# A change to a kernel

A Trainium2 kernel in Tile for eight cores. Each change is traced through the code before it is run; then its result is given, and at the end why.

## The inputs

From the reference program:

~~~python
kernel_name = 'mk_xattn_seq_d1_seqx_r4_1e631f'
~~~

The reference program's inputs, by name, type and shape, before any split over the cores:

~~~text
x: bfloat16 [32, 256, 256]
ctx_768: bfloat16 [32, 256, 192]
L0_xattn_ln1_g: bfloat16 [256]
L0_xattn_ln1_b: bfloat16 [256]
L0_xattn_ln2_g: bfloat16 [256]
L0_xattn_ln2_b: bfloat16 [256]
L0_xattn_ln3_g: bfloat16 [256]
L0_xattn_ln3_b: bfloat16 [256]
L0_xattn_sa_wq: bfloat16 [256, 1024]
L0_xattn_sa_wk: bfloat16 [256, 1024]
L0_xattn_sa_wv: bfloat16 [256, 1024]
L0_xattn_sa_wo: bfloat16 [1024, 256]
L0_xattn_sa_bo: bfloat16 [256]
L0_xattn_ca_wq: bfloat16 [256, 1024]
L0_xattn_ca_wk: bfloat16 [192, 1024]
L0_xattn_ca_wv: bfloat16 [192, 1024]
L0_xattn_ca_wo: bfloat16 [1024, 256]
L0_xattn_ca_bo: bfloat16 [256]
L0_xattn_ff_w1: bfloat16 [256, 2048]
L0_xattn_ff_b1: bfloat16 [2048]
L0_xattn_ff_w2: bfloat16 [1024, 256]
L0_xattn_ff_b2: bfloat16 [256]
~~~

## The kernel

This version passes the check below.

~~~python
import concourse.bass as bass
import concourse.tile as tile
from concourse import mybir
from concourse.masks import make_identity
BF = mybir.dt.bfloat16
F32 = mybir.dt.float32
ACTF = mybir.ActivationFunctionType
OP = mybir.AluOpType
ET = mybir.EngineType
NB = 4
LO, HI = 1e-20, 1e20
P = 128
GROUPS = [list(range(8))]
def input_shard_spec():
    s = (("core_a", "core_b", "hbm"), None, None)
    return {"x": s, "ctx_768": s}
def kernel(tc, ins, outs):
    nc = tc.nc
    I = {k.replace("L0_xattn_", ""): v for k, v in ins.items()}
    out = outs[0]
    V, A, T, G = nc.vector, nc.scalar, nc.tensor, nc.gpsimd
    out_v = out[:, :, :].rearrange("(r b) (p i) d -> b p r (i d)", b=NB, i=2)
    from contextlib import ExitStack
    with ExitStack() as es:
        const = es.enter_context(tc.sbuf_pool(name="const", bufs=1))
        work = es.enter_context(tc.sbuf_pool(name="work", bufs=2))
        ptp = es.enter_context(tc.sbuf_pool(name="ptp", bufs=4))
        keep = es.enter_context(tc.sbuf_pool(name="keep", bufs=NB))
        ps_s = es.enter_context(tc.psum_pool(name="ps_s", bufs=2))
        ps_o = es.enter_context(tc.psum_pool(name="ps_o", bufs=1))
        ps_m = es.enter_context(tc.psum_pool(name="ps_m", bufs=3))
        xin = const.tile([P, NB, 2, 256], BF, name="xin")
        cin = const.tile([P, NB, 2, 256], BF, name="cin")
        x_v = I["x"][:, :, :].rearrange("b (p i) d -> p b (i d)", i=2)
        c_v = I["ctx_768"][:, :, :].rearrange("b (p i) d -> p b i d", i=2)
        def load_x(a, z):
            nc.sync.dma_start(out=xin[:, a:z].rearrange("p b i d -> p b (i d)"), in_=x_v[:, a:z])
        def wload(name, kp, eng):
            w = I[name]
            K, N = w.shape
            t = const.tile([kp, K // kp, N], BF, name="w_" + name)
            eng.dma_start(out=t[:], in_=w[:, :].rearrange("(k p) n -> p k n", p=kp))
            return t
        def wload_ctx(name, eng):
            w = I[name]
            t = const.tile([P, 2, 1024], BF, name="w_" + name)
            eng.dma_start(out=t[:, 0, :], in_=w[0:128, :])
            eng.dma_start(out=t[0:64, 1, :], in_=w[128:192, :])
            return t
        vec1 = const.tile([4, P], BF, name="vec1")
        vec2 = const.tile([24, P], BF, name="vec2")
        ident = const.tile([P, P], BF, name="ident")
        make_identity(nc, ident[:])
        mhalf = const.tile([P, 2], F32, name="mhalf")
        G.memset(mhalf[:], -0.5)
        warm = const.tile([P, 2], F32, name="warm")
        def load_vec(dst, nm, eng=A):
            eng.dma_start(out=dst, in_=I[nm][:].rearrange("(k p) -> k p", p=P))
        def load_c(a, z):
            for b in range(a, z):
                nc.sync.dma_start(out=cin[:, b, :, 0:192], in_=c_v[:, b])
        load_x(0, 1)
        load_c(0, 1)
        load_vec(vec1[0:2, :], "ln1_g")
        load_vec(vec1[2:4, :], "ln1_b")
        A.activation(warm[:], mhalf[:], ACTF.Exp)
        cwk = wload_ctx("ca_wk", nc.sync)
        wq = const.tile([P, 2, 1024], BF, name="w_sa_wq")
        wk = const.tile([P, 2, 1024], BF, name="w_sa_wk")
        for lo, hi in ((0, 256), (256, 1024)):
            if lo:
                cwv = wload_ctx("ca_wv", nc.sync)
            for t, nm in ((wq, "sa_wq"), (wk, "sa_wk")):
                nc.sync.dma_start(out=t[:, :, lo:hi], in_=I[nm][:, lo:hi].rearrange("(k p) n -> p k n", p=P))
        wv = wload("sa_wv", P, nc.sync)
        load_x(1, 2)
        load_x(2, 4)
        load_c(1, 4)
        bob = {}
        def load_bias(nm, eng=nc.sync):
            t = const.tile([P, 256], BF, name="b_" + nm)
            eng.dma_start(out=t[:], in_=I[nm][:].partition_broadcast(P))
            bob[nm] = t
        load_bias("sa_bo", A)
        wo = wload("sa_wo", P, nc.sync)
        load_vec(vec2[0:2, :], "ln2_g", nc.sync)
        load_vec(vec2[2:4, :], "ln2_b", nc.sync)
        cwq = wload("ca_wq", P, nc.sync)
        load_bias("ca_bo")
        cwo = wload("ca_wo", P, nc.sync)
        load_vec(vec2[4:6, :], "ln3_g", nc.sync)
        load_vec(vec2[6:8, :], "ln3_b", nc.sync)
        load_vec(vec2[8:24, :], "ff_b1", nc.sync)
        load_bias("ff_b2")
        w1 = wload("ff_w1", P, nc.sync)
        w2 = wload("ff_w2", P, nc.sync)
        cols1 = const.tile([P, 4], F32, name="cols1")
        cols2 = const.tile([P, 24], F32, name="cols2")
        vaug = {}
        for w in ("s", "c"):
            for n in range(2):
                t = const.tile([P, 2, 16, 65], BF, name=f"vaug{w}{n}")
                vaug[w, n] = t
        cTt = []
        for n in range(2):
            t = const.tile([P, 2, 2, P], BF, name=f"cT{n}")
            cTt.append(t)
        rz = const.tile([P, 2, NB, 4, 2, 4], F32, name="rz")
        every = [const.tile([P, 8, 512 + 16 * b], BF, name=f"every{b}") for b in range(2)]
        flag = const.tile([1, 1], mybir.dt.int32, name="flag")
        red = const.tile([P, 2], F32, name="red")
        redb = const.tile([P, 1], BF, name="redb")
        tm = {}
        class St(dict):
            def __init__(self, b):
                self.b = b
            def __setitem__(self, k, v):
                tm[self.b, k] = clk.pe
                dict.__setitem__(self, k, v)
        def aged(b, key, dt):
            return lambda: (b, key) in tm and clk.pe - tm[b, key] >= dt
        S = [St(b) for b in range(NB)]
        def vec_cols(dst, src, n):
            pv = ps_m.tile([P, 24], BF, name="pm")
            T.transpose(pv[:, :n], src[:], ident[:n, :n])
            V.tensor_copy(dst[:], pv[:, :n])
        class Clock:
            def __init__(self):
                self.pe = self.a = self.v = 0.0
            def act(self, c):
                self.a = max(self.a, self.pe) + c
            def dve(self, c):
                self.v = max(self.v, self.pe) + c
            def mm(self, units):
                self.pe += units * 0.262
        clk = Clock()
        def ln_stats(x):
            st = work.tile([P, 2, 6], F32, name="st", bufs=4)
            mv = work.tile([P, 2, 2], F32, name="mv", bufs=4)
            for i in range(2):
                V.bn_stats(st[:, i, :], x[:, i, :])
            for i in range(2):
                V.bn_aggr(mv[:, i, :], st[:, i, :])
            clk.dve(1.0)
            rs = work.tile([P, 2], F32, name="rs", bufs=4)
            G.tensor_scalar_add(rs[:], mv[:, :, 1], 1e-5)
            G.tensor_tensor(rs[:], rs[:], mhalf[:], op=OP.pow)
            return x, mv, rs
        def ln_apply(x, mv, rs, name, eng=V):
            if eng is V:
                clk.dve(0.66)
            xn = keep.tile([P, 2, 256], BF, name=name)
            for i in range(2):
                eng.tensor_scalar(xn[:, i, :], x[:, i, :], mv[:, i, 0:1], rs[:, i : i + 1], op0=OP.subtract, op1=OP.mult)
            return xn
        def ln_T(xn, c, gi, tag, acts=()):
            pt = ps_m.tile([P, 2, 256], BF, name="pm")
            for k in range(2):
                for i in range(2):
                    T.transpose(pt[:, k, i * P : (i + 1) * P], xn[:, i, k * P : (k + 1) * P], ident[:])
            clk.dve(0.33 * (2 - len(acts)))
            clk.act(0.36 * len(acts))
            hT = work.tile([P, 2, 256], BF, name="hT" + tag[:3])
            for k in range(2):
                if k in acts:
                    A.activation(hT[:, k, :], pt[:, k, :], ACTF.Identity, bias=c[:, gi + 2 + k : gi + 3 + k], scale=c[:, gi + k : gi + k + 1])
                else:
                    V.tensor_scalar(hT[:, k, :], pt[:, k, :], c[:, gi + k : gi + k + 1], c[:, gi + 2 + k : gi + 3 + k], op0=OP.mult, op1=OP.add)
            return hT
        def evac(eng, o, i):
            fa = max(clk.a, clk.pe) + 0.478
            fv = max(clk.v, clk.pe) + 0.598
            if fa <= fv:
                clk.a = fa
                A.copy(o, i)
            else:
                clk.v = fv
                V.tensor_copy(o, i)
        def add_bias(x, bias, name, nb):
            t = keep.tile([P, 2, 256], F32, name=name, bufs=nb)
            for i in range(2):
                G.tensor_tensor(t[:, i, :], x[:, i, :], bias[:], op=OP.add)
            return t
        def halves(src, t):
            return t[:].rearrange("p i k t -> p k i t") if src == "cT" else t[:].rearrange("p k (i t) -> p k i t", i=2)
        def c_projT(b, key, src, w, kp, c, eng):
            def f():
                hT = halves(src, S[b][src])
                ps = ps_m.tile([P, 2, 256], F32, name="pm")
                for j in range(2):
                    m = 2 * c + j
                    for k in range(2):
                        T.matmul(ps[:, j, :].rearrange("p (i t) -> p i t", i=2), lhsT=w[:, k, m * P : (m + 1) * P], rhs=hT[:, k], start=k == 0, stop=k == 1)
                t = work.tile([P, 2, 256], BF, name=f"{key}{c}")
                evac(eng, t[:], ps[:])
                S[b][key, c] = t
            return (2, f, aged(b, src, 4.0 if src == "cT" and b else 1.2))
        def c_projV(b, a, src, w, kp, i, n, eng):
            def f():
                hT = halves(src, S[b][src])
                t = vaug[a, b % 2]
                ps = ps_m.tile([P, 8, 64], F32, name="pm")
                for k in range(2):
                    T.matmul(ps[:].rearrange("p a b -> p (a b)"), lhsT=hT[:, k, i], rhs=w[:, k, n * 512 : (n + 1) * 512], start=k == 0, stop=k == 1)
                evac(eng, t[:, i, n * 8 : (n + 1) * 8, 0:64], ps[:])
            return (2, f, aged(b, src, 4.0 if src == "cT" and b else 1.2))
        def c_ln1(b):
            def f():
                x = xin[:, b]
                S[b]["st1"] = ln_stats(x)
                if b:
                    S[b]["xb0"] = add_bias(x, bob["sa_bo"], "xb0", 4)
            return (0, f, lambda: True)
        def c_st(b, n):
            def f():
                S[b][f"st{n}"] = ln_stats(S[b][f"yst{n}"])
            return (0, f, aged(b, f"yst{n}", 0.3))
        def c_xn(b, n, eng=V):
            def f():
                S[b][f"xn{n}"] = ln_apply(*S[b][f"st{n}"], f"xn{n}", eng)
            return (0, f, aged(b, f"st{n}", 2.0))
        def c_lnT(b, src, dst, c, gi, acts=()):
            def f():
                S[b][dst] = ln_T(S[b][src], c, gi, dst, acts)
            return (1.2, f, aged(b, src, 1.2))
        def dma_T(dst, src):
            nc.sync.dma_start_transpose(out=dst.rearrange("p i k t -> p (i k) t"), in_=src.rearrange("p i d -> p (i d)"))
        def c_ctxD(b):
            def f():
                dma_T(cTt[b % 2][:], cin[:, b])
                S[b]["cT"] = cTt[b % 2]
            return (0, f, lambda: True)
        def c_xnD(b, n):
            def f():
                xn = ln_apply(*S[b][f"st{n}"], f"xn{n}")
                t = work.tile([P, 2, 2, P], BF, name="xnT")
                dma_T(t[:], xn[:])
                S[b][f"xT{n}"] = t
            return (0, f, aged(b, f"st{n}", 2.0))
        def c_lnD(b, n, dst, c, gi):
            def f():
                t = S[b][f"xT{n}"]
                hT = work.tile([P, 2, 256], BF, name="hT" + dst[:3])
                clk.dve(0.3)
                for k in range(2):
                    V.tensor_scalar(hT[:, k, :].rearrange("p (i t) -> p i t", i=2), t[:, :, k, :], c[:, gi + k : gi + k + 1], c[:, gi + 2 + k : gi + 3 + k], op0=OP.mult, op1=OP.add)
                S[b][dst] = hT
            return (0, f, aged(b, f"xT{n}", 4.5))
        def c_ctxT(b):
            def f():
                ptc = ps_m.tile([P, 2, 2, P], BF, name="pm")
                cT = cTt[b % 2]
                for i in range(2):
                    for k in range(2):
                        T.transpose(ptc[:, i, k, :], cin[:, b, i, k * P : (k + 1) * P], ident[:])
                    (A.copy if b == 0 else V.tensor_copy)(cT[:, i], ptc[:, i])
                clk.act(0.5)
                S[b]["cT"] = cT
            return (1.2, f, lambda: True)
        def c_oT(a, b, g):
            def f():
                osb = S[b]["osb", a, g]
                pt = ps_m.tile([P, 2, 2, P], BF, name="pm")
                for i in range(2):
                    for m in range(2):
                        T.transpose(pt[:, i, m, :], osb[:, i, m * P : (m + 1) * P], ident[:])
                t = work.tile([P, 2, 2, P], BF, name=f"oT{g}")
                V.tensor_copy(t[:], pt[:])
                clk.dve(0.331)
                S[b]["oT", a, g] = t
            return (1.0, f, lambda: True)
        ys = {}
        def ybuf(b):
            if b not in ys:
                ys[b] = work.tile([P, 272], BF, name="y1")
            return ys[b]
        def check_z():
            t = work.tile([P, 2, 256], F32, name="x1")
            r = rz[:].rearrange("p a b g i h -> p (a b g i h)")
            V.tensor_scalar(t[:, 0, :], r, LO, None, op0=OP.is_ge)
            V.scalar_tensor_tensor(t[:, 1, :], r, HI, t[:, 0, :], op0=OP.is_le, op1=OP.mult, accum_out=red[:, 0:1])
            V.tensor_scalar(ybuf(1)[:, 256:272], red[:, 0:1].to_broadcast([P, 16]), 255.5, None, op0=OP.is_lt)
        def any_bad():
            V.tensor_reduce(red[:, 1:2], every[1][:, :, 512:528], axis=mybir.AxisListType.XY, op=OP.add)
            V.tensor_copy(redb[:], red[:, 1:2])
            pf = ps_m.tile([1, 1], F32, name="pm")
            T.matmul(pf[:], lhsT=redb[:], rhs=vaug["s", 0][:, 0, 0, 64:65], start=True, stop=True)
            V.tensor_scalar(flag[:], pf[:], 0.5, None, op0=OP.is_gt)
        ready_op = set()
        by_dma = {(0, 0), (0, 1), (0, 2), (1, 0), (0, 3), (1, 1), (1, 2)}
        def c_oproj(a, b):
            w, bias, res, xo, xbn = ((wo, "ca_bo", "xb0", "st2", "xb1"), (cwo, "ff_b2", "xb1", "st3", "xb2"))[a]
            def half(i):
                def f():
                    if i == 0:
                        S[b]["po", a] = ps_m.tile([P, 2, 256], F32, name="pm")
                    ps = S[b]["po", a]
                    for m in range(8):
                        T.matmul(ps[:, i, :], lhsT=S[b]["oT", a, m // 2][:, i, m % 2, :], rhs=w[:, m, :], start=m == 0, stop=m == 7)
                    if i == 0:
                        return
                    clk.dve(0.602)
                    x1 = work.tile([P, 2, 256], F32, name=f"x{a + 1}")
                    V.tensor_tensor(x1[:], ps[:], S[b][res][:], op=OP.add)
                    S[b]["y" + xo] = x1
                    S[b][xbn] = add_bias(x1, bob[bias], xbn, 3 + a)
                return (4, f, lambda: (a, b) in ready_op and (i == 0 or ("po", a) in S[b]))
            return [half(0), half(1)]
        def c_ff1(b, m):
            def f():
                if m == 0:
                    S[b]["gT"] = [work.tile([P, 256], BF, name=f"gT{q}") for q in range(8)]
                hT = S[b]["hT3"]
                if b == 0 and m < 2 or m % 2 == 0:
                    pg = ps_m.tile([P, 2, 256], F32, name="pm")
                else:
                    pg = ps_s.tile([P, 2, 2, 256], F32, name="ps")[:, 0]
                for j, mm in enumerate((m + 8, m)):
                    for k in range(2):
                        T.matmul(pg[:, j, :], lhsT=w1[:, k, mm * P : (mm + 1) * P], rhs=hT[:, k, :], start=k == 0, stop=k == 1)
                clk.act(0.36)
                clk.dve(0.4)
                ge = ptp.tile([P, 256], BF, name="ge")
                A.activation(ge[:], pg[:, 0, :], ACTF.Gelu, bias=cols2[:, 8 + 8 + m : 9 + 8 + m])
                V.scalar_tensor_tensor(S[b]["gT"][m][:], pg[:, 1, :], cols2[:, 8 + m : 9 + m], ge[:], op0=OP.add, op1=OP.mult)
            return (2, f, lambda: True)
        def c_ff2(b):
            def f():
                ps = [ps_m.tile([P, 256], F32, name="pm") for _ in range(2)]
                n = 272 if b == 1 else 256
                dst = [every[b % 2][:, :, 0:256], every[b % 2][:, :, 256 : 256 + n]]
                with tc.collective(replica_groups=GROUPS, shared_outs=dst, sems=2) as cc:
                    inc = []
                    for i in range(2):
                        for m in range(8):
                            T.matmul(ps[i][:], lhsT=S[b]["gT"][m][:, i * P : (i + 1) * P], rhs=w2[:, m, :], start=m == 0, stop=m == 7)
                        y = ybuf(b) if i else work.tile([P, 256], BF, name="y0")
                        clk.dve(0.335)
                        V.tensor_tensor(y[:, 0:256], ps[i][:], S[b]["xb2"][:, i, :], op=OP.add)
                        inc.append(cc.remote_dma_broadcast_einops(dst[i], y[:, 0 : n if i else 256], remote_sem=cc.sems[i], repeat="R p f -> S p R f"))
                    for i in range(2):
                        cc.wait_inc(cc.sems[i], inc[i], acquire=[dst[i]])
                for i in range(2):
                    nc.sync.dma_start(out=out_v[b][:, :, i * 256 : (i + 1) * 256], in_=dst[i][:, :, 0:256])
            return (8, f, lambda: True)
        def scores(a, b, g):
            q, k = (("q", "k"), ("cq", "ck"))[a]
            qT, kT = S[b][q, g], S[b][k, g]
            pTs = []
            pss = []
            clk.mm(5)
            clk.act(1.85)
            for mm in range(2):
                ps = ps_s.tile([P, 2, 2, 256], F32, name="ps")
                for jt in range(2):
                    for h in range(2):
                        T.matmul(ps[:, h, jt, :], lhsT=kT[h * 64 : h * 64 + 64, mm, jt * P : (jt + 1) * P], rhs=qT[h * 64 : h * 64 + 64, mm, :], start=True, stop=True)
                pss.append(ps)
            for mm in range(2):
                pT = ptp.tile([P, 2, 2, 256], BF, name="pT")
                A.activation(pT[:], pss[mm][:], ACTF.Exp, scale=0.125)
                pTs.append(pT)
            return pTs
        def av(a, b, g, pTs, i, spare=False):
            va = vaug["sc"[a], b % 2]
            if i == 0:
                S[b]["osb", a, g] = work.tile([P, 2, 256], BF, name="osb", bufs=4)
                if (a, b) in by_dma:
                    S[b]["oT", a, g] = work.tile([P, 2, 2, P], BF, name=f"oT{g}")
            osb = S[b]["osb", a, g]
            po = ps_m.tile([P, 4, 65], F32, name="pm") if spare else ps_o.tile([P, 4, 65], F32, name="po")
            for mm in range(2):
                for h in range(2):
                    for jt in range(2):
                        T.matmul(po[:, 2 * mm + h, :], lhsT=pTs[mm][:, h, jt, i * P : (i + 1) * P], rhs=va[:, jt, 4 * g + 2 * mm + h, :], start=jt == 0, stop=jt == 1)
            clk.mm(2)
            clk.dve(0.55)
            r = rz[:, a, b, g, i, :]
            V.reciprocal(r, po[:, :, 64])
            V.tensor_tensor(osb[:, i, :].rearrange("p (h d) -> p h d", d=64), po[:, :, 0:64], r.unsqueeze(2).to_broadcast([P, 4, 64]), op=OP.mult)
            if (a, b) in by_dma:
                if i:
                    dma_T(S[b]["oT", a, g][:], osb[:])
        def attn_safe(a, b, g):
            q, k = (("q", "k"), ("cq", "ck"))[a]
            qT, kT, va = S[b][q, g], S[b][k, g], vaug["sc"[a], b % 2]
            osb = S[b]["osb", a, g] = work.tile([P, 2, 256], BF, name="osb", bufs=4)
            for i in range(2):
                ps = ps_s.tile([P, 2, 2, 256], F32, name="ps")
                for mm in range(2):
                    for h in range(2):
                        T.matmul(ps[:, h, mm, :], lhsT=qT[h * 64 : h * 64 + 64, mm, i * P : (i + 1) * P], rhs=kT[h * 64 : h * 64 + 64, mm, :], start=True, stop=True)
                mx = work.tile([P, 2, 2], F32, name="st", bufs=4)
                V.tensor_reduce(mx[:], ps[:], axis=mybir.AxisListType.X, op=OP.max)
                V.tensor_scalar_mul(mx[:], mx[:], -0.125)
                pr = ptp.tile([P, 2, 2, 256], BF, name="pT")
                for mm in range(2):
                    for h in range(2):
                        A.activation(pr[:, h, mm, :], ps[:, h, mm, :], ACTF.Exp, bias=mx[:, h, mm : mm + 1], scale=0.125)
                pt = ps_m.tile([P, 8, P], BF, name="pm")
                for n in range(8):
                    h, mm, jt = n // 4, n // 2 % 2, n % 2
                    T.transpose(pt[:, n, :], pr[:, h, mm, jt * P : (jt + 1) * P], ident[:])
                pT = ptp.tile([P, 8, P], BF, name="pT")
                V.tensor_copy(pT[:], pt[:])
                po = ps_o.tile([P, 4, 65], F32, name="po")
                for n in range(8):
                    h, mm, jt = n // 4, n // 2 % 2, n % 2
                    T.matmul(po[:, 2 * mm + h, :], lhsT=pT[:, n, :], rhs=va[:, jt, 4 * g + 2 * mm + h, :], start=jt == 0, stop=jt == 1)
                r = rz[:, a, b, g, i, :]
                V.reciprocal(r, po[:, :, 64])
                V.tensor_tensor(osb[:, i, :].rearrange("p (h d) -> p h d", d=64), po[:, :, 0:64], r.unsqueeze(2).to_broadcast([P, 4, 64]), op=OP.mult)
        def run(l):
            for c, f, _ in l:
                f()
                clk.mm(c)
        todo = []
        def add(release, deadline, chunk):
            todo.append((deadline, len(todo), release, chunk))
        phases = [(0, 0), (0, 1), (0, 2), (1, 0), (0, 3), (1, 1), (1, 2), (1, 3)]
        at = {p: 4 * n for n, p in enumerate(phases)}
        for b in range(NB):
            t = at[0, b]
            old = at[0, b - 2] if b > 1 else -9
            if b:
                add(1 if b == 1 else 0, max(t - 5, 2), c_ln1(b))
                add(2, max(t - 3, 3), c_xnD(b, 1) if b > 1 else c_xn(b, 1))
                add(2, max(t - 2, 3), c_lnD(b, 1, "hT1", cols1, 0) if b > 1 else c_lnT(b, "xn1", "hT1", cols1, 0))
            for c in range(4):
                if b or c:
                    add(old + c, t + c - 0.5, c_projT(b, "q", "hT1", wq, P, c, "v"))
                    add(old + c, t + c - 0.5, c_projT(b, "k", "hT1", wk, P, c, "a"))
            for n in range(2):
                for i in range(2):
                    add(old + 5, t + 2 * n + 0.9, c_projV(b, "s", "hT1", wv, P, i, n, "a"))
            ro = t + 6
            t = at[1, b]
            old = at[1, b - 2] if b > 1 else -9
            d0 = min(max(t - 5, ro + 1), ro + 3)
            if b:
                add(old + 4, t - 5.5, c_ctxD(b))
            for h in c_oproj(0, b):
                add(ro, d0, h)
            add(ro, d0 + 0.5, c_st(b, 2))
            add(ro, min(d0 + 1, t - 2), c_xnD(b, 2))
            add(ro, min(d0 + 2, t - 1), c_lnD(b, 2, "hT2", cols2, 0))
            for c in range(4):
                if b or c > 2:
                    add(max(old + c, (t + c - 2) * (b == 3)), t + c - 1, c_projT(b, "ck", "cT", cwk, P, c, "a"))
                add(max(old + c, (t + c - 2) * (b == 3)), t + c - 0.5, c_projT(b, "cq", "hT2", cwq, P, c, "a"))
            for n in range(2):
                for i in range(0 if b else 1, 2):
                    add(max(old + 5, (t + 2 * n - 2) * (b == 3)), t + 2 * n + 0.5, c_projV(b, "c", "cT", cwv, P, i, n, "a"))
            if b < 3:
                ro = t + 6
                d0 = min(ro + 3, 31)
                for h in c_oproj(1, b):
                    add(ro, d0, h)
                add(ro, d0 + 0.5, c_st(b, 3))
                add(ro, d0 + 1, c_xnD(b, 3) if b == 0 else c_xn(b, 3, G if b == 2 else V))
                if b < 2:
                    add(ro, d0 + 1.5, c_lnT(b, "xn3", f"hT3_{b}", cols2, 4) if b else c_lnD(b, 3, "hT3_0", cols2, 4))
        todo.sort(key=lambda x: x[:2])
        left = [sum(x[3][0] for x in todo)]
        def pop(cyc, quota, force):
            spent = 0
            nz = 0
            while todo and (spent < quota or force):
                n = None
                for j, (d, _, rl, (c, f, r)) in enumerate(todo):
                    if force and d > cyc + 1.01:
                        break
                    if (c == 0 and nz) or rl > cyc:
                        continue
                    if r():
                        n = j
                        break
                if n is None:
                    if not force or todo[0][0] > cyc + 1.01:
                        break
                    n = 0
                d, _, rl, (c, f, r) = todo.pop(n)
                f()
                nz = c == 0
                clk.mm(c)
                left[0] -= c
                spent += c
            return spent
        with tc.manual_schedule(engines={ET.PE, ET.Activation, ET.DVE, ET.Pool, ET.SP}):
            G.memset(cin[:, :, :, 192:256], 0.0)
            for t in [cwk, cwv]:
                G.memset(t[64:128, 1, :], 0.0)
            S[0]["st1"] = ln_stats(xin[:, 0])
            pw = ps_s.tile([P, 2, 2, 256], F32, name="ps")
            def heat(k):
                for n in range(k):
                    T.matmul(pw[:, n % 2, 0, 0:P], lhsT=ident[:], rhs=ident[:], start=True, stop=True)
            heat(24)
            vec_cols(cols1, vec1, 4)
            run([c_ctxT(0)])
            run([c_xn(0, 1)])
            heat(4)
            run([c_projT(0, "ck", "cT", cwk, P, 0, "a")])
            run([c_lnT(0, "xn1", "hT1", cols1, 0)])
            run([c_projT(0, "ck", "cT", cwk, P, c, "a") for c in range(1, 3)])
            for t in (vaug["c", 0], vaug["s", 0], vaug["s", 1], vaug["c", 1]):
                G.memset(t[:, :, :, 64:65], 1.0)
            run([c_projT(0, "q", "hT1", wq, P, 0, "v"), c_projT(0, "k", "hT1", wk, P, 0, "a")])
            run([c_projV(0, "c", "cT", cwv, P, 0, n, "a") for n in range(2)])
            pend = None
            late = None
            for cyc in range(32):
                a, b = phases[cyc // 4]
                if cyc == 3:
                    vec_cols(cols2, vec2, 24)
                g = cyc % 4
                pT = scores(a, b, g)
                budget = left[0] / (32 - cyc)
                sp = 0
                if pend is not None:
                    pa, pb, pg, ppT = pend
                    av(pa, pb, pg, ppT, 0)
                    if late is not None:
                        if late[:2] not in by_dma:
                            run([c_oT(*late)])
                        if late[2] == 3:
                            ready_op.add(late[:2])
                    sp += pop(cyc, budget / 2, False)
                    av(pa, pb, pg, ppT, 1, sp < 3)
                    late = (pa, pb, pg)
                else:
                    S[0]["xb0"] = add_bias(xin[:, 0], bob["sa_bo"], "xb0", 4)
                pop(cyc, budget - sp, False)
                pop(cyc, 0, True)
                if cyc == 31:
                    S[0]["hT3"] = S[0]["hT3_0"]
                    run([c_ff1(0, m) for m in range(2)])
                pend = (a, b, g, pT)
            while todo:
                run([todo.pop(0)[3]])
            pa, pb, pg, ppT = pend
            for b in range(1, 3):
                S[b]["hT3"] = S[b].get(f"hT3_{b}")
            av(pa, pb, pg, ppT, 0)
            run([c_oT(*late)])
            run([c_ff1(0, m) for m in range(2, 4)])
            av(pa, pb, pg, ppT, 1)
            run([c_ff1(0, m) for m in range(4, 6)])
            run([c_oT(pa, pb, pg)])
            run([c_ff1(0, m) for m in range(6, 8)])
            run([c_ff1(1, 0)])
            run([c_ff2(0)])
            run(c_oproj(1, 3))
            check_z()
            run([c_ff1(1, 1), c_st(3, 3)])
            run([c_ff1(1, m) for m in range(2, 4)])
            run([c_lnT(2, "xn3", "hT3", cols2, 4, (0, 1)), c_xn(3, 3)])
            run([c_ff1(1, m) for m in range(4, 8)])
            run([c_ff1(2, 0)])
            run([c_ff2(1)])
            run([c_ff1(2, m) for m in range(1, 4)])
            run([c_lnT(3, "xn3", "hT3", cols2, 4, (0, 1))])
            run([c_ff1(2, m) for m in range(4, 8)])
            run([c_ff1(3, 0)])
            run([c_ff2(2)])
            run([c_ff1(3, m) for m in range(1, 8)])
            run([c_ff2(3)])
            any_bad()
            bad = nc.values_load(flag[0:1, 0:1], min_val=0, max_val=1)
        ys.clear()
        with tc.If(bad > 0):
            for b in range(NB):
                S[b] = St(b)
                run([c_ln1(b)])
                if not b:
                    S[0]["xb0"] = add_bias(xin[:, 0], bob["sa_bo"], "xb0", 4)
                run([c_xn(b, 1), c_lnT(b, "xn1", "hT1", cols1, 0)])
                for c in range(4):
                    run([c_projT(b, "q", "hT1", wq, P, c, "v"), c_projT(b, "k", "hT1", wk, P, c, "a")])
                run([c_projV(b, "s", "hT1", wv, P, i, n, "a") for n in range(2) for i in range(2)])
                run([c_ctxT(b)])
                run([c_projT(b, "ck", "cT", cwk, P, c, "a") for c in range(4)])
                run([c_projV(b, "c", "cT", cwv, P, i, n, "a") for n in range(2) for i in range(2)])
                for a in range(2):
                    if a:
                        run([c_st(b, 2), c_xn(b, 2), c_lnT(b, "xn2", "hT2", cols2, 0)])
                        run([c_projT(b, "cq", "hT2", cwq, P, c, "a") for c in range(4)])
                    for g in range(4):
                        attn_safe(a, b, g)
                        run([c_oT(a, b, g)])
                    run(c_oproj(a, b))
                run([c_st(b, 3), c_xn(b, 3), c_lnT(b, "xn3", "hT3", cols2, 4)])
                run([c_ff1(b, m) for m in range(8)])
                if b == 1:
                    G.memset(ybuf(1)[:, 256:272], 0.0)
                run([c_ff2(b)])
~~~

## The check

Each version is built for the chip and then run in the instruction-level simulator with its race detector on. The run must end, and the outputs must be finite and agree with the reference within bounds. A version can fail by a data race, a semaphore race, a deadlock, NaN or inf, wrong values, a read of memory that it has not written, or a refusal by the build. The simulator fills memory that was never written with NaN and refuses most reads of bytes that still belong to an earlier tile. Tile gives a tile its slot at its first write; tiles of one tag take their slots in the order in which the code first writes them, while other ready work may be reordered; a deadlock over slots is found when the kernel is built.

## Change 1, to the kernel above

~~~diff
--- before.py
+++ after.py
@@ -324,7 +324,7 @@
                 A.activation(ge[:], pg[:, 0, :], ACTF.Gelu, bias=cols2[:, 8 + 8 + m : 9 + 8 + m])
                 V.scalar_tensor_tensor(S[b]["gT"][m][:], pg[:, 1, :], cols2[:, 8 + m : 9 + m], ge[:], op0=OP.add, op1=OP.mult)
             return (2, f, lambda: True)
-        def c_ff2(b):
+        def c_ff2(b, mid=()):
             def f():
                 ps = [ps_m.tile([P, 256], F32, name="pm") for _ in range(2)]
                 n = 272 if b == 1 else 256
@@ -338,11 +338,89 @@
                         clk.dve(0.335)
                         V.tensor_tensor(y[:, 0:256], ps[i][:], S[b]["xb2"][:, i, :], op=OP.add)
                         inc.append(cc.remote_dma_broadcast_einops(dst[i], y[:, 0 : n if i else 256], remote_sem=cc.sems[i], repeat="R p f -> S p R f"))
+                        if i == 0:
+                            run(mid)
                     for i in range(2):
                         cc.wait_inc(cc.sems[i], inc[i], acquire=[dst[i]])
                 for i in range(2):
                     nc.sync.dma_start(out=out_v[b][:, :, i * 256 : (i + 1) * 256], in_=dst[i][:, :, 0:256])
             return (8, f, lambda: True)
+        def h_oproj(b, i):
+            def f():
+                ps = ps_m.tile([P, 256], F32, name="pm")
+                for m in range(8):
+                    T.matmul(ps[:], lhsT=S[b]["oT", 1, m // 2][:, i, m % 2, :], rhs=cwo[:, m, :], start=m == 0, stop=m == 7)
+                x = work.tile([P, 256], F32, name=f"x2h{i}", bufs=1)
+                V.tensor_tensor(x[:], ps[:], S[b]["xb1"][:, i, :], op=OP.add)
+                st = work.tile([P, 6], F32, name="sth", bufs=2)
+                mv = work.tile([P, 2], F32, name="mvh", bufs=2)
+                V.bn_stats(st[:], x[:])
+                V.bn_aggr(mv[:], st[:])
+                rs = work.tile([P, 1], F32, name="rsh", bufs=2)
+                G.tensor_scalar_add(rs[:], mv[:, 1:2], 1e-5)
+                G.tensor_tensor(rs[:], rs[:], mhalf[:, 0:1], op=OP.pow)
+                S[b]["lnh", i] = x, mv, rs
+                xb = work.tile([P, 256], F32, name=f"xb2h{i}", bufs=1)
+                G.tensor_tensor(xb[:], x[:], bob["ff_b2"][:], op=OP.add)
+                S[b]["xbh", i] = xb
+            return (4, f, None)
+        def h_xn(b, i):
+            def f():
+                x, mv, rs = S[b]["lnh", i]
+                xn = work.tile([P, 256], BF, name=f"xnh{i}", bufs=1)
+                V.tensor_scalar(xn[:], x[:], mv[:, 0:1], rs[:], op0=OP.subtract, op1=OP.mult)
+                S[b]["xnh", i] = xn
+            return (0, f, None)
+        def h_lnT(b, i):
+            def f():
+                xn = S[b]["xnh", i]
+                pt = ps_m.tile([P, 2, P], BF, name="pm")
+                for k in range(2):
+                    T.transpose(pt[:, k, :], xn[:, k * P : (k + 1) * P], ident[:])
+                hT = work.tile([P, 2, P], BF, name=f"hTh{i}", bufs=1)
+                for k in range(2):
+                    A.activation(hT[:, k, :], pt[:, k, :], ACTF.Identity, bias=cols2[:, 6 + k : 7 + k], scale=cols2[:, 4 + k : 5 + k])
+                S[b]["hTh", i] = hT
+            return (0.6, f, None)
+        def h_ff1(b, i, m2):
+            def f():
+                hT = S[b]["hTh", i]
+                if m2 % 2 == 0:
+                    pg = ps_m.tile([P, 2, 2, P], F32, name="pm")
+                else:
+                    pg = ps_s.tile([P, 2, 2, 256], F32, name="ps")[:, 0].rearrange("p a (b t) -> p a b t", b=2)
+                for q in range(2):
+                    m = 2 * m2 + q
+                    for j, mm in enumerate((m + 8, m)):
+                        for k in range(2):
+                            T.matmul(pg[:, q, j, :], lhsT=w1[:, k, mm * P : (mm + 1) * P], rhs=hT[:, k, :], start=k == 0, stop=k == 1)
+                for q in range(2):
+                    m = 2 * m2 + q
+                    ge = ptp.tile([P, P], BF, name="ge")
+                    gt = work.tile([P, P], BF, name=f"gTh{i}_{m}", bufs=1)
+                    A.activation(ge[:], pg[:, q, 0, :], ACTF.Gelu, bias=cols2[:, 16 + m : 17 + m])
+                    V.scalar_tensor_tensor(gt[:], pg[:, q, 1, :], cols2[:, 8 + m : 9 + m], ge[:], op0=OP.add, op1=OP.mult)
+                    S[b]["gTh", i, m] = gt
+            return (2, f, None)
+        def h_ff2(b, mid):
+            def f():
+                dst = [every[b % 2][:, :, i * 256 : (i + 1) * 256] for i in range(2)]
+                with tc.collective(replica_groups=GROUPS, shared_outs=dst, sems=2) as cc:
+                    inc = []
+                    for i in range(2):
+                        ps = ps_o.tile([P, 256], F32, name="po")
+                        for m in range(8):
+                            T.matmul(ps[:], lhsT=S[b]["gTh", i, m][:], rhs=w2[:, m, :], start=m == 0, stop=m == 7)
+                        y = work.tile([P, 256], BF, name=f"y{i}")
+                        V.tensor_tensor(y[:], ps[:], S[b]["xbh", i][:], op=OP.add)
+                        inc.append(cc.remote_dma_broadcast_einops(dst[i], y[:], remote_sem=cc.sems[i], repeat="R p f -> S p R f"))
+                        if i == 0:
+                            run(mid)
+                    for i in range(2):
+                        cc.wait_inc(cc.sems[i], inc[i], acquire=[dst[i]])
+                for i in range(2):
+                    nc.sync.dma_start(out=out_v[b][:, :, i * 256 : (i + 1) * 256], in_=dst[i])
+            return (8, f, None)
         def scores(a, b, g):
             q, k = (("q", "k"), ("cq", "ck"))[a]
             qT, kT = S[b][q, g], S[b][k, g]
@@ -550,21 +628,23 @@
             run([c_ff1(0, m) for m in range(6, 8)])
             run([c_ff1(1, 0)])
             run([c_ff2(0)])
-            run(c_oproj(1, 3))
+            run([h_oproj(3, 0)])
             check_z()
-            run([c_ff1(1, 1), c_st(3, 3)])
-            run([c_ff1(1, m) for m in range(2, 4)])
-            run([c_lnT(2, "xn3", "hT3", cols2, 4, (0, 1)), c_xn(3, 3)])
+            run([c_ff1(1, m) for m in range(1, 4)])
+            run([c_lnT(2, "xn3", "hT3", cols2, 4, (0, 1)), h_xn(3, 0)])
             run([c_ff1(1, m) for m in range(4, 8)])
             run([c_ff1(2, 0)])
             run([c_ff2(1)])
             run([c_ff1(2, m) for m in range(1, 4)])
-            run([c_lnT(3, "xn3", "hT3", cols2, 4, (0, 1))])
+            run([h_lnT(3, 0)])
             run([c_ff1(2, m) for m in range(4, 8)])
-            run([c_ff1(3, 0)])
-            run([c_ff2(2)])
-            run([c_ff1(3, m) for m in range(1, 8)])
-            run([c_ff2(3)])
+            run([h_ff1(3, 0, 0)])
+            run([c_ff2(2, [h_oproj(3, 1)])])
+            run([h_ff1(3, 0, 1), h_xn(3, 1)])
+            run([h_ff1(3, 0, m) for m in range(2, 4)])
+            run([h_lnT(3, 1)])
+            run([h_ff1(3, 1, m) for m in range(2)])
+            run([h_ff2(3, [h_ff1(3, 1, m) for m in range(2, 4)])])
             any_bad()
             bad = nc.values_load(flag[0:1, 0:1], min_val=0, max_val=1)
         ys.clear()
~~~

### Trace

1. The diff, in order.
- `c_ff2(b, mid=())`: runs `mid` after the first broadcast, inside the collective.
- `h_oproj`: one `pm` bank; new tags `x2h{i}`, `sth`, `mvh`, `rsh`, `xb2h{i}`; reads `oT`, `xb1`, `cwo`.
- `h_xn`: tag `xnh{i}`.
- `h_lnT`: one `pm` bank; tag `hTh{i}`.
- `h_ff1`: `pm` or `ps`; tags `ge` and `gTh{i}_{m}`.
- `h_ff2`: `po`, `y0`, `y1`, `every[1]`, two semaphores.
- Tail: batch 3 goes through the half functions. `c_oproj(1, 3)`, `c_st(3, 3)`, `c_xn(3, 3)`, `c_lnT(3, ...)`, `c_ff1(3, ...)` and `c_ff2(3)` leave the main path. The `If` block keeps the old functions.

2. PSUM banks. `ps_s` is 2 × 4096 B = 4 banks, `ps_o` is 1 and `ps_m` is 3, so 8 in all. `h_ff1` makes `[P, 2, 2, P]` F32 = 2048 B in `pm`, one bank. The odd case takes `ps[:, 0]`, shape [P, 2, 256], and splits it to [P, 2, 2, 128], also one bank. `h_ff2` puts [P, 256] F32 = 1024 B in `po`. No bank is added.

3. Does an accumulation group in the shared bank lose its sum? In `h_ff1`, q=0 j=0 runs k=0 with start and k=1 with stop, then j=1, then q=1. Each group is complete before the next `start` clears the bits. The Trainium skill's PSUM page says that only bits are cleared and data stay. The reads by `A` and `V` follow all eight matmuls, and the tile dependencies order them. Closed.

4. Does `mid` inside `c_ff2(2)` starve on `pm`? `ps[0]` is first written, then read by the `V.tensor_tensor` ahead of `mid`. `h_oproj(3, 1)` first-writes its `pm`, then `ps[1]` takes a third. Three slots exist, and each tile's reader follows its writer without needing a later tile. In `h_ff2`, the i=0 `po` is read before `mid`. `h_ff1(3, 1, 2)` uses `pm` and `h_ff1(3, 1, 3)` uses `ps`; the i=1 `po` then follows a finished reader. No cycle.

5. Who writes the batch 3 operands? `oT` for (1, 3): `c_oT(*late)` makes g=2, and `c_oT(pa, pb, pg)` makes g=3, with g=0 and 1 in the loop. All four come before `h_oproj(3, 0)`. The half i=1 is read after `c_ff1(2, 7)` and `h_ff1(3, 0, 0)`. No further `oT` tile is first-written before the `If`, so the slots stay. `xb1` of batch 3 is the last of its tag in the main path and also stays live.

6. Names across the halves, first trip. `h_oproj(3, 0)` sets `lnh,0` and `xbh,0`. `h_xn(3, 0)` sets `xnh,0`, `h_lnT(3, 0)` sets `hTh,0`, and `h_ff1(3, 0, 0)` sets `gTh,0,0` and `gTh,0,1`. Trips m2 = 1, 2, 3 give m = 2 to 7, all before `h_ff2`. Half 1: `h_oproj(3, 1)` is in `mid`, `h_xn(3, 1)` after it, then `h_lnT`, then `h_ff1` 0 and 1, with 2 and 3 in the second `mid`. The i=1 matmuls in `h_ff2` come after that `mid`. Every name exists before its read.

7. Are the column indices right? The Gelu half in `c_ff1` has bias column 8 + 8 + m with weight block m + 8; `h_ff1` uses `cols2[:, 16 + m]` with j=0, block m + 8. The linear half uses column 8 + m with j=1, block m. LN3 scale is columns 4 and 5, bias 6 and 7, matching gi = 4. Rows: half i covers `x[:, i, :]`, the same slice that `dst[i]` carries. Values agree.

8. `y1` and the flag columns. First writes go `ybuf(0)`, `ybuf(1)` in `check_z`, `ybuf(2)`, then the new `y1`. With two slots the last takes batch 1's slot after its broadcast has read it. `dst` in `h_ff2` is columns 0:256 and 256:512 of `every[1]`, so columns 512:528 keep batch 1's flags for `any_bad`. Closed.

9. Operands. GpSimd's compute takes only SBUF operands: `mv`, `rs`, `mhalf`, `x`, `bob`, `xb`. Each `V.tensor_tensor` has one PSUM input. The ACT scale and bias are [P, 1]. All legal.

10. SBUF, `const`, bytes per partition. Eleven tiles of 4096 (`xin`, `cin`, `cwk`, `cwv`, `wq`, `wk`, `wv`, `wo`, `cwq`, `cwo`, `w2`) = 45056. `w1` 8192. `vec1`, `vec2`, `ident` 768. Biases 1536. `vaug` 4 × 4160 = 16640. `cT` 2048. `rz` 1024. `every` 8192 + 8448 = 16640. Small tiles at 32-byte padding: 64 + 32 + 96 + 96 = 288. Sum 92192.

11. SBUF, the other pools before the change.
- `work`: st, mv, rs 512; three `hT` tags 6144; sixteen projection tags × 2048 = 32768; `xnT` 2048; four `oT` tags 8192; `y1` 1088; `y0` 1024; `x1` and `x2` 8192; eight `gT` tags 8192; `osb` 4096. Sum 72256.
- `ptp`: 8192 + 2048 = 10240.
- `keep`: `xn1` to `xn3` 12288; `xb0` 8192; `xb1` 6144; `xb2` 8192. Sum 34816.
Total 92192 + 72256 + 10240 + 34816 = 209504. The Trainium skill's SBUF page gives 224 KiB less 16 KiB of descriptor scratch, 212992 B. The room left is 3488 B.

12. Growth. `x2h` 2 × 1024 = 2048. `xb2h` 2048. `xnh` 2 × 512 = 1024. `hTh` 2 × 512 = 1024. `gTh` 16 × 256 = 4096. `sth`, `mvh`, `rsh` 64 each = 192. Sum 10432.

13. Is any old tag freed to pay for it? The `If` block still calls `c_oproj(1, b)`, `c_ff1` and `c_ff2` for all four batches, and batches 0 to 2 use them in the main path. So `x2`, `xb2`, `xn3`, `gT{q}` and `hT3` keep their tags and `bufs`; no `bufs` value falls. The new tags are named differently, so they share nothing except `ge`, `y0`, `y1`. The new total is 219936 B, above 212992 by 6944 B. Padding could only raise it.

14. Weighing. Dataflow, indices, slots and bank use all close. The space sum does not: a 10432 B growth meets 3488 B of room, on every schedule, before any instruction runs. What remains open is whether the builder's limit is exactly 208 KiB per partition; at the full 224 KiB the version would fit. The forecast is a refusal by the build for lack of SBUF.

Verdict before the run: the build refuses it (chance of passing: 24 in 100).

### Result

The version was refused by the build.

~~~text
ValueError: Not enough space for pool "keep" with 34 kb per partition, max_allocated=0 in MemoryType.SB. There was 27.0625 kb per partition left
Pool allocated at kernel.py:34
~~~

## Trying a fix

Step 13 found it. Pool `keep` needs 34 kb (34816 B) and finds 27.0625 kb (27712 B), so 7104 B lack: the step's 6944 plus 160 unlisted. Repair: let `gTh`, `x2h` and `xb2h`, 8192 B together, use the existing tags `gT{m}`, `x2` and `xb2`.

~~~diff
--- before.py
+++ after.py
@@ -351,5 +351,5 @@
                 for m in range(8):
                     T.matmul(ps[:], lhsT=S[b]["oT", 1, m // 2][:, i, m % 2, :], rhs=cwo[:, m, :], start=m == 0, stop=m == 7)
-                x = work.tile([P, 256], F32, name=f"x2h{i}", bufs=1)
+                x = work.tile([P, 256], F32, name="x2")
                 V.tensor_tensor(x[:], ps[:], S[b]["xb1"][:, i, :], op=OP.add)
                 st = work.tile([P, 6], F32, name="sth", bufs=2)
@@ -361,5 +361,5 @@
                 G.tensor_tensor(rs[:], rs[:], mhalf[:, 0:1], op=OP.pow)
                 S[b]["lnh", i] = x, mv, rs
-                xb = work.tile([P, 256], F32, name=f"xb2h{i}", bufs=1)
+                xb = keep.tile([P, 256], F32, name="xb2", bufs=4)
                 G.tensor_tensor(xb[:], x[:], bob["ff_b2"][:], op=OP.add)
                 S[b]["xbh", i] = xb
@@ -398,5 +398,5 @@
                     m = 2 * m2 + q
                     ge = ptp.tile([P, P], BF, name="ge")
-                    gt = work.tile([P, P], BF, name=f"gTh{i}_{m}", bufs=1)
+                    gt = work.tile([P, P], BF, name=f"gT{m}")
                     A.activation(ge[:], pg[:, q, 0, :], ACTF.Gelu, bias=cols2[:, 16 + m : 17 + m])
                     V.scalar_tensor_tensor(gt[:], pg[:, q, 1, :], cols2[:, 8 + m : 9 + m], ge[:], op0=OP.add, op1=OP.mult)
~~~

The three tags free 8192 B against 7104 B short, leaving 1088 B. The new risk is slots. Half 0 of `gT{m}` follows `c_ff2(1)` and half 1 follows `c_ff2(2)`; `x2` takes the slots of batches 1 and 2, already normalised; `xb2` takes the fourth slot and batch 0's, read in `c_ff2(0)`. No wait points forward. A fault behind the space refusal, in the half functions or in `mid` inside a collective, remains possible. Chance of passing: 85 in 100.

The patched version passed the check.

The run confirms that giving back 8192 B is enough for the build and that the shared slots pass the check; the patched version was not run on a chip. The patch cures the fault. It gives up private buffers: half 1's `gT{m}` tiles, for instance, now wait for batch 2's readers in `c_ff2(2)`. `xnh{i}` and `hTh{i}` could likewise use `xn3` and `hThT3`, for 2048 B, by the code alone. No line was tested alone.

## Why change 1 failed

Without `offset=`, the build reserves SBUF per tag, as the largest tile's bytes times `bufs`, whether or not the tiles are live together, and all pools open at the same time must fit in the partition. That they must fit comes from the message; the budget is the one on the Trainium skill's SBUF page. Before the change, batch 3 went through `c_oproj`, `c_ff1` and `c_ff2` under the same tags as the earlier batches, so it needed no tag of its own. The half functions add tags of 10432 B, and every old tag keeps its `bufs`.

On a chip. The build refuses this version, so no program exists and nothing reaches a chip.

The trace in hindsight. The forecast was right, and steps 10 to 13 decided it. Step 13's overshoot is 160 B below the one that the message implies, a remainder that the printed lines do not explain. The refusal settles step 14's doubt: under a full 224 KiB the version would have fitted, so the budget near 208 KiB applies. The refused version never ran; the patched version did, and its pass agrees with the dataflow findings of steps 3 to 8, though under other tags.

To carry over. When a change adds tags while the old ones stay, add the padded bytes of every new tag's largest tile times its `bufs` to the pool totals and compare with the roughly 208 KiB usable per partition.
